# A change to a kernel

A Trainium2 kernel in raw Bass. Each change is traced through the code before it is run; then its result is given, and at the end why.

## The inputs

From the reference program:

~~~python
kernel_name = 'mk_conv_preact_d4_conv_nchw64_r2_4673d9'
~~~

The reference program's inputs, by name, type and shape:

~~~text
x: float32 [8, 32, 128, 128]
L0_conv_conv_w: float32 [32, 32, 3, 3]
L0_conv_conv_b: float32 [32]
L0_conv_bn_gamma: float32 [32]
L0_conv_bn_beta: float32 [32]
L0_conv_filt_x: float32 [1, 1, 3, 3]
L0_conv_filt_y: float32 [1, 1, 3, 3]
L1_conv_weight: float32 [32, 32, 3, 3]
L1_conv_bias: float32 [32]
L1_conv_op_w: float32 [81, 9]
L1_conv_op_b: float32 [81]
L2_conv_gate_w: float32 [1]
L2_conv_gate_b: float32 [1]
L3_conv_w1r: float32 [32, 32, 16, 16]
L3_conv_w1i: float32 [32, 32, 16, 16]
L3_conv_w2r: float32 [32, 32, 16, 16]
L3_conv_w2i: float32 [32, 32, 16, 16]
L3_conv_conv_w: float32 [32, 32, 3, 3]
L3_conv_conv_b: float32 [32]
~~~

## The kernel

This version passes the check below. Parts that the changes do not touch are left out, as marked.

~~~python
from contextlib import ExitStack
import concourse.bass as bass
from concourse import mybir
F32 = mybir.dt.float32
BF16 = mybir.dt.bfloat16
ALU = mybir.AluOpType
ACT = mybir.ActivationFunctionType
AX = mybir.AxisListType
B, C, H, W = 8, 32, 128, 128
P = 128
G = P // C
RB = H // G
PW = W + 2
CR = 4
CHUNKS = RB // CR
NPX = CR * W
TAPS = 9
STACKS = 3
COMBOS = 21
MODES = 16
KX = 2 * MODES
BIAS_ROWS = 3
# ... lines 23 to 27 left out
PR, PC = 3, 4
PIX = PR * PC
LANES = (PR + 2) * (PC + 2)
PHASES = PC + 2
NU = W // PC
HP = H + 1
ROWS = B * HP + 2
XROW = PHASES * NU * C
NROW = PHASES * NU
STEPS = TAPS * PIX
NV = 4
BLOCKS = -(-B * HP // (PR * 4 * NV))
FILL = 8
FILLS = -(-STEPS // FILL)
# ... lines 42 to 48 stand in the diff
HALVES = 2
YPW = W + 4
# ... lines 51 to 56 left out
NCONST = _at
def tap_pair(s, q):
# ... lines 59 to 61 left out
    return (8, k) if k < TAPS else None
def columns_of(m):
# ... lines 64 to 69 stand in the diff
    def __init__(self, eng, sem):
        self.eng, self.sem, self.n = eng, sem, 0
# ... lines 72 to 77 left out
def after(eng, sem, n):
    if n > 0:
        eng.wait_ge(sem, n)
def four_layers(nc, x, conv0_w, conv0_b, bn_gamma, bn_beta, filt_x, filt_y, conv1_w, mix1_w, conv1_b, op_rows,
# ... lines 82 to 84 left out
    xcl = dram("xcl", (ROWS, XROW))
    nimg = dram("nimg", (ROWS, NROW))
    op_dram = dram("op_dram", (TAPS, 1 + TAPS, TAPS, PC))
    w_dram = dram("w_dram", (C, STEPS * C))
# ... lines 89 to 95 left out
        return bass.AP(tensor=t, offset=(b * HP + 1) * n, ap=[[n, H], [1, n]])
    def separators(t, n):
        return bass.AP(tensor=t, offset=0, ap=[[HP * n, B + 1], [1, n]])
    def last_row(t, n):
        return bass.AP(tensor=t, offset=(ROWS - 1) * n, ap=[[n, 1], [1, n]])
# ... lines 101 to 104 left out
    with ExitStack() as ctx:
        def sb(name, shape, dt=F32):
            return ctx.enter_context(nc.sbuf_tensor(name, shape, dt))
        def once(name):
            return ctx.enter_context(nc.semaphore(name))
        counted = []
        def sem(name):
            counted.append(once(name))
# ... lines 113 to 119 stand in the diff
        bias = sb("bias", [P, 3])
        st = sb("st", [P, C, 6])
        dev = sb("dev", [P, C, 2])
        dev2 = sb("dev2", [P, C, 2])
        agg0 = sb("agg0", [P, 2])
        col0 = sb("col0", [P, 4])
        mu = sb("mu", [P, C])
# ... lines 127 to 143 left out
        r2 = sb("r2", [P, W])
# ... lines 145 to 147 left out
        gray = sb("gray", [P, W + 4])
        dog = sb("dog", [P, W + 2])
        ps = ctx.enter_context(nc.psum_tensor("ps", [P, 8, NPX], F32))
        def part(at, n, rows=P):
            return arena[0:rows, at:at + n]
        def planes(at, width=W):
            return part(at, C * width).rearrange("p (c w) -> p c w", c=C)
# ... lines 155 to 163 stand in the diff
            return part(at, XROW).rearrange("p (f u c) -> p f u c", f=PHASES, u=NU)
        xt = [planes(0), planes(22656)]
# ... lines 166 to 182 stand in the diff
        xn3 = [planes(12288), planes(20480)]
        cpad = [part(24576 + XSPAN * n, XSPAN).rearrange("p (r w) -> p r w", w=PW) for n in range(2)]
        lo3 = part(33416, 2 * G * NPX).rearrange("p (a g n) -> p a g n", a=2, g=G)
        z = part(37512, C * 2 * KX).rearrange("p (c r x) -> p c r x", c=C, r=2)
        cs = part(39560, 2 * 2 * 4 * MODES * B).rearrange("p (r t x y b) -> p r t x y b", r=2, t=2, x=4, y=MODES)
        crossed = part(41608, 2 * NPX).rearrange("p (a n) -> p a n", a=2)
        wm = part(8192, 4 * C * 64).rearrange("p (t k m) -> p t k m", t=2, k=2 * C)
# ... lines 190 to 195 left out
        def const(name, rows=P):
# ... lines 197 to 209 left out
        const_loaded, shift_loaded, par_loaded, zero_ready, init_done, w0_loaded = (once(n) for n in (
            "const_loaded", "shift_loaded", "par_loaded", "zero_ready", "init_done", "w0_loaded"))
        zero_made, zero_stored, op_taken, op_placed, op_loaded, mix_loaded, delta_ready, ends_zero = (once(n) for n in (
            "zero_made", "zero_stored", "op_taken", "op_placed", "op_loaded", "mix_loaded", "delta_ready", "ends_zero"))
        step = once("step")
        conv0_mm, conv0_evac, conv0_stat = (once(n) for n in ("conv0_mm", "conv0_evac", "conv0_stat"))
        x_loaded, y_stored = two("x_loaded"), two("y_stored")
        bn_dev, bn_mat, bn_ready = (once(n) for n in ("bn_dev", "bn_mat", "bn_ready"))
        xt_loaded, yt_loaded, x1_stored, xn1_stored, norm_stored = (two(n) for n in (
            "xt_loaded", "yt_loaded", "x1_stored", "xn1_stored", "norm_stored"))
        relu_main, relu_done, c5_mm, c3_mm, c3_sq, c5_used, c3_used = (once(n) for n in (
# ... lines 221 to 228 stand in the diff
            "x2_done", "gray_mm", "gray_done", "dog_mm", "dog_copy", "sob_mm", "sob_sq", "mag_sum", "mag_root", "att_tanh", "gain_done", "att_mul", "x3_done"))
        bands_ready, halo_ready, dfth_mm, dfth_copy, dftw_mm, dftw_copy, conv3_mm, conv3_evac = (once(n) for n in (
            "bands_ready", "halo_ready", "dfth_mm", "dfth_copy", "dftw_mm", "dftw_copy", "conv3_mm", "conv3_evac"))
        wm_loaded, spec_mm, spec_cross, spec_copy, spec_stored, spec_loaded = (once(n) for n in (
# ... lines 233 to 237 left out
            eng.nop(nofuse=True)
        block = ctx.enter_context(nc.Block())
# ... lines 240 to 249 stand in the diff
                for h0 in (0, H // 2):
                    sp.dma_start(tile[h0:h0 + H // 2, :, :], src[h0:h0 + H // 2]).then_inc(loaded, 16)
            def x_in(b):
                own = x[b].rearrange("c (g r) w -> g c (r w)", g=G)
                rows = x[b].rearrange("c (g r) w -> g c r w", g=G)
                for g in range(G):
                    sp.dma_start(raw[b % 2][C * g:C * g + C, :], own[g]).then_inc(x_loaded[b % 2], 16)
                for g in range(1, G):
                    sp.dma_start(halo[C * g:C * g + C, b % 2, 0, :], rows[g - 1, :, RB - 1, :]).then_inc(x_loaded[b % 2], 16)
                    sp.dma_start(halo[C * g - C:C * g, b % 2, 1, :], rows[g, :, 0, :]).then_inc(x_loaded[b % 2], 16)
            def zeros_out():
                sp.wait_ge(zero_made, 1)
                sp.dma_start(separators(xcl, XROW), zero[0:B + 1, :]).then_inc(zero_stored, 16)
                sp.dma_start(last_row(xcl, XROW), zero[0:1, :]).then_inc(zero_stored, 16)
                sp.dma_start(separators(nimg, NROW), zero[0:B + 1, 0:NROW]).then_inc(zero_stored, 16)
                sp.dma_start(last_row(nimg, NROW), zero[0:1, 0:NROW]).then_inc(zero_stored, 16)
                sp.dma_start(w_dram.ap(), zero[:, 0:STEPS * C]).then_inc(zero_stored, 16)
            def operator_in():
                for j in range(TAPS):
                    cols = slice(18 * P, 18 * P + TAPS * C) if j == 8 else slice(TAPS * P * (j // 4), TAPS * P * (j // 4 + 1))
                    rows = op_rows[BIAS_ROWS - 1:BIAS_ROWS + TAPS, cols]
                    if j == 8:
                        own = rows.rearrange("r (k c) -> r k c", c=C)[:, :, 0:PC]
                    else:
                        own = rows.rearrange("r (k q c) -> r k q c", q=4, c=C)[:, :, j % 4, 0:PC]
                    sp.dma_start(op_dram.ap()[j], own).then_inc(op_taken, 16)
            def place_tap(j):
                dy, dx = divmod(j, 3)
                for a in range(PR):
                    col = PC * a * C + (PC + 2) * (a + dy) + dx
                    for my in range(3):
                        lane = (PC + 2) * (a + my)
                        dst = bass.AP(tensor=w_dram, offset=lane * STEPS * C + col, ap=[[PIX * C, 3 * TAPS], [STEPS * C + C + 1, PC]])
                        src = op_dram.ap()[j, 1 + 3 * my:4 + 3 * my].rearrange("r k b -> (r k) b")
                        sp.dma_start(dst, src, allow_slow_non_contiguous=True).then_inc(op_placed, 16)
                    dst = bass.AP(tensor=w_dram, offset=LANES * STEPS * C + col, ap=[[PIX * C, TAPS], [C + 1, PC]])
                    sp.dma_start(dst, op_dram.ap()[j, 0], allow_slow_non_contiguous=True).then_inc(op_placed, 16)
            sp.dma_start(k[:, :], consts[:, 0:NCONST]).then_inc(const_loaded, 16)
# ... lines 288 to 291 left out
            for dst, src in ((fil[:, 0:TAPS], filt_x.partition_broadcast(P)), (fil[:, TAPS:], filt_y.partition_broadcast(P)),
                             (bias[:, 1:2], conv1_b), (bias[:, 2:3], conv3_b),
# ... lines 294 to 308 stand in the diff
                sp.wait_ge(gn0.out, b - 1)
                x_in(b)
# ... lines 311 to 314 left out
            sp.wait_ge(gn0.out, B)
            rows_in(yt[0], image(y_dram, 0), yt_loaded[0])
# ... lines 317 to 335 stand in the diff
                    dst = bass.AP(tensor=l1_dram, offset=first_row(m, q) * C * W, ap=[[W, C], [C * W, PR * n], [1, W]])
                    sp.dma_start(dst, stag[C * q:C * q + C, 0:n, :, :].rearrange("p n a w -> p (n a) w")).then_inc(l1_stored, 16)
            for h in range(B + 1):
# ... lines 339 to 345 left out
                sp.dma_start(x1_dram[h - 1], xt[par]).then_inc(x1_stored[par], 16)
# ... lines 347 to 350 left out
                sp.dma_start(image_rows(xcl, h - 1, XROW), xn1[par].rearrange("p f u c -> p (f u c)")).then_inc(xn1_stored[par], 16)
                if h + 1 < B:
                    sp.wait_ge(x1_stored[par], 16 * ((h - 1) // 2 + 1))
                    rows_in(xt[par], image(x, h + 1), xt_loaded[par])
                if h <= 3:
                    if h == 1:
# ... lines 357 to 375 stand in the diff
                sp.wait_ge(norm_stored[par], 16 * (B // 2))
                sp.wait_ge(x1_stored[par], 16 * (B // 2))
# ... lines 378 to 381 left out
            for m in range(BLOCKS):
                if m + 2 < BLOCKS:
                    sp.wait_ge(fill_mm, FILLS * (m + 1))
                    norms_in(m + 2)
                if m:
# ... lines 387 to 399 stand in the diff
            layer1_out(BLOCKS - 1)
            l1_in(1)
            sp.wait_ge(l1_stored, 64 * BLOCKS)
# ... lines 403 to 458 left out
            sp.dma_start(arena[0:KX, 8192:8192 + C * B * 2 * MODES], spec_dram.rearrange("x o m -> x (o m)")).then_inc(spec_loaded, 16)
# ... lines 460 to 475 left out
        def _(pe):
# ... lines 477 to 505 left out
            def conv0(b, half):
                pe.wait_ge(gn0.out, b + 1)
                after(pe, conv0_evac, 2 * b + half - 1)
                conv(w_conv0, xpad[b % 2], half, 4 * half).then_inc(conv0_mm, 1)
# ... lines 510 to 544 left out
            pe.wait_ge(op_loaded, 64)
            pe.wait_ge(mix_loaded, 16 * 4 * G)
# ... lines 547 to 600 stand in the diff
                for d in range(5):
                    m = pe.matmul(ps[:, 5, W:2 * W], dogm[:, d, :], gray[:, d:d + W], start=d == 0, stop=d == 4)
# ... lines 603 to 610 left out
            def dft_rows(t, n):
                pe.wait_ge(gn3.out, 4 * t + n + 1)
                after(pe, dfth_copy, 4 * t + n - 1)
                for c in range(QC * n, QC * n + QC):
                    at = 2 * KX * (c % QC)
                    m = pe.matmul(ps[:, 6 + n % 2, at:at + 2 * KX], xn3[t % 2][:, c, :], const("dft_h"), start=True, stop=True)
                m.then_inc(dfth_mm, 1)
            def dft_columns(t):
                pe.wait_ge(dfth_copy, 4 * (t + 1))
                after(pe, dftw_copy, 2 * t)
                for half in range(2):
                    for xx in range(4):
                        for q in range(4):
                            for r in range(2):
                                at = 256 + (4 * half + xx) * 2 * MODES
# ... lines 626 to 636 left out
            def conv3(t, half, taps):
                if taps[0] == 0:
                    if half == 0:
                        pe.wait_ge(halo_ready, t + 1)
                    after(pe, conv3_evac, 2 * t + half)
                m = conv(w_conv3, cpad[t % 2], half, 0, taps)
# ... lines 643 to 649 stand in the diff
                for n in range(4):
                    if t >= 2 and n < 2:
# ... lines 652 to 654 left out
                if 0 <= t < B:
                    after(pe, dftw_copy, 2 * t)
# ... lines 657 to 679 left out
            def mix_spectrum():
                for grp in range(4):
                    for m_ in range(KX):
                        x8, ky = 2 * grp + m_ // MODES, m_ % MODES
                        t, xx = divmod(x8, 4)
                        for q in range(4):
                            rows, at = slice(C * q, C * q + C), 2 * C * (q % 2)
# ... lines 687 to 697 left out
            with pe.Fori(0, B) as b:
# ... lines 699 to 709 left out
                for half in range(2):
# ... lines 711 to 715 left out
                    for c in range(16 * half, 16 * half + 16):
                        rows, at = slice(2 * C * (c % 2), 2 * C * (c % 2) + 2 * C), W * (c % 16 // 4)
# ... lines 718 to 720 left out
        def _(act):
            for q in range(G):
                for dx in range(3):
                    act.dma_start(w_conv0[C * q:C * q + C, :, dx, :], conv0_w[C * dx:C * dx + C, :, :]).then_inc(w0_loaded, 16)
# ... lines 725 to 751 left out
            def relu(h, q):
# ... lines 753 to 760 left out
                nc.scalar.copy(tile[:, :, 0:4], tile[:, :, W:YPW]).then_inc(relu_done, 1)
            def gradient(h, n):
                act.wait_ge(c3_mm, 8 * h + n + 1)
                after(act, c3_used, 8 * h + n - 1)
# ... lines 765 to 773 stand in the diff
                if h == 0:
                    act.wait_ge(ends_zero, 1)
                own = r2[:, :].rearrange("p (q u) -> p q u", q=PC)
                nc.scalar.activation(rn6[:, 1:1 + PC, :], own, ACT.Sqrt)
                nc.scalar.activation(rn6[:, 0, 1:NU], own[:, PC - 1, 0:NU - 1], ACT.Sqrt)
                nc.scalar.activation(rn6[:, PHASES - 1, 0:NU - 1], own[:, 0, 1:NU], ACT.Sqrt).then_inc(norm_root, 1)
# ... lines 780 to 804 left out
                        norm_roots(h - 1)
            def tanh_out(m, f):
# ... lines 807 to 833 stand in the diff
                    after(act, dftw_mm, t)
                nc.scalar.copy(z[:, QC * n:QC * n + QC, :, :].rearrange("p c r x -> p (c r x)"), ps[:, 6 + n % 2, :]).then_inc(dfth_copy, 1)
# ... lines 836 to 849 left out
            for t in range(-2, B + 1):
                if 0 <= t + 1 < B:
# ... lines 852 to 856 left out
                    nc.scalar.copy(gray[:, 2:W + 2], ps[:, 5, 0:W]).then_inc(gray_done, 1)
                if t >= 2:
                    conv3_out(t - 2, 1)
                if 0 <= t + 1 < B:
                    act.wait_ge(dog_mm, t + 2)
                    nc.scalar.copy(dog[:, 1:W + 1], ps[:, 5, W:2 * W]).then_inc(dog_copy, 1)
# ... lines 863 to 865 left out
                    nc.scalar.activation(rn[:, :], ps[:, 5, 3 * W:4 * W], ACT.Square).then_inc(sob_sq, 1)
# ... lines 867 to 876 left out
                if 0 <= t + 1 < B:
                    act.wait_ge(mag_root, t + 2)
                    nc.scalar.activation(r2[:, :], rn[:, :], ACT.Tanh, scale=gate_h[:, 0:1], bias=gate_h[:, 1:2]).then_inc(att_tanh, 1)
# ... lines 880 to 889 left out
            for grp in range(4):
                act.wait_ge(spec_mm, grp + 1)
                after(act, spec_copy, grp - 1)
                for q in range(4):
                    at = 2 * C * (q % 2) + C
# ... lines 895 to 899 left out
            with act.Fori(0, B) as b:
                act.wait_ge(idfth_mm, START + 2 * b)
                nc.scalar.copy(v2b, v2[:, :, bass.ds(b, 1), :].rearrange("p o b m -> p (o b) m")).then_inc(slice_done, 1)
                for half in range(2):
                    act.wait_ge(idfth_mm, START + 2 * b + half + 1)
                    act.wait_ge(idftw_mm, START + 2 * b)
                    for n in range(2):
                        m = nc.scalar.copy(u[:, 8 * half + 4 * n:8 * half + 4 * n + 4, :].rearrange("p a n -> p (a n)"), ps[:, 2 * half + n, :])
                    m.then_inc(idfth_copy, 1)
        @block.gpsimd
        def _(pool):
            for s in counted:
                pool.sem_inc(s, START)
            nc.gpsimd.memset(powers[:, :], -0.5)
# ... lines 914 to 919 stand in the diff
            pool.wait_ge(gn0.shifted, B + 1)
            nc.gpsimd.tensor_tensor(root[:, :], sd[:, :], powers[:, :], ALU.pow).then_inc(gn0.root, 1)
            for h in range(B):
                pool.wait_ge(gn1.out, 4 * (h + 1))
# ... lines 924 to 929 stand in the diff
                tile, l1 = xd[i % 3], ld_first if i == 0 else ld[i == 1]
                pool.wait_ge(xd_loaded[i % 3], 16 * (i // 3 + 1))
                pool.wait_ge(ld_loaded[i % 2], 32 * (i // 2 + 1))
                for q in range(4):
                    nc.gpsimd.tensor_tensor(quarter(tile, q), quarter(tile, q), quarter(l1, q), ALU.add).then_inc(x2_done, 1)
            tail_sum(0)
            tail_sum(1)
            for t in range(B):
# ... lines 938 to 943 left out
                for g in range(G):
                    above, own, below = (slice(C * (n % G), C * (n % G) + C) for n in (g - 1, g, g + 1))
# ... lines 946 to 949 left out
        def _(dve):
# ... lines 951 to 969 left out
            def group_shift(gn, n):
                dve.wait_ge(gn.var, n + 1)
                nc.vector.tensor_scalar(sd[:, :], ps[:, 4, 0:C], GN_EPS, None, ALU.add).then_inc(gn.shifted, 1)
# ... lines 973 to 985 left out
            def image_norm(b):
# ... lines 987 to 998 left out
                nc.vector.scalar_tensor_tensor(out=col0[:, 2:3], in0=col0[:, 1:2], scalar=col0[:, 1:2], in1=agg0[:, 1:2],
                                               op0=ALU.mult, op1=ALU.add).then_inc(gn0.dev, 1)
                dve.wait_ge(gn0.var, b + 1)
                nc.vector.tensor_scalar(col0[:, 3:4], ps[:, 5, 0:1], GN_EPS, None, ALU.add).then_inc(gn0.shifted, 1)
# ... lines 1003 to 1018 left out
            def operator_parts():
                nc.vector.memset(norms, 1.0)
                eye = const("eye_o")
                for tap in range(TAPS):
                    dy, dx = divmod(tap, 3)
                    for a in range(PR):
                        at, lane = PIX * tap + PC * a, (PC + 2) * (a + dy) + dx
# ... lines 1026 to 1042 left out
            def circulants(taps):
                dve.wait_ge(shift_loaded, 16 * (2 + 3 * G))
# ... lines 1045 to 1065 left out
            nc.vector.bn_aggr(bagg[:, :], bst[:, :, :].rearrange("p a s -> p (a s)")).then_inc(bn_dev, 1)
# ... lines 1067 to 1080 left out
            nc.vector.tensor_scalar(sd[:, :], ps[:, 1, C:2 * C], BN_EPS, None, ALU.add).then_inc(gn0.shifted, 1)
# ... lines 1082 to 1096 left out
            nc.vector.memset(rn6[:, PHASES - 1, NU - 1:NU], 0.0).then_inc(ends_zero, 1)
            def curvature(h, n):
                own = xt[h % 2][:, 4 * n:4 * n + 4, :].rearrange("p c w -> p (c w)")
# ... lines 1100 to 1102 left out
                nc.vector.tensor_tensor(own, own, ps[:, n % 2, :], ALU.add).then_inc(c5_used, 1)
                dve.wait_ge(c3_sq, 8 * h + n + 1)
                dve.wait_ge(c5_used, 8 * h + n + 1)
                nc.vector.tensor_tensor(own, own, sq[:, n % 2, :], ALU.add).then_inc(c3_used, 1)
# ... lines 1107 to 1110 left out
            def half_norm(h):
                dve.wait_ge(gn1.ready, h + 1)
                dve.wait_ge(xn1_stored[h % 2], 16 * (h // 2))
                for q in (2, 3):
                    for c in range(QC * q, QC * q + QC):
                        m = nc.vector.tensor_scalar(xn1[h % 2][:, 1:1 + PC, :, c].rearrange("p f u -> p u f"),
                                                    xt[h % 2][:, c, :].rearrange("p (u f) -> p u f", f=PC), rstd[:, gn1.slot + h % 2, c:c + 1],
                                                    nmr[:, gn1.slot + h % 2, c:c + 1], ALU.mult, ALU.add)
# ... lines 1119 to 1125 stand in the diff
                for n in range(8):
                    if n == 1 and h:
# ... lines 1128 to 1133 left out
                    if n in (4, 5) and h:
                        for q in (2 * n - 8, 2 * n - 7):
# ... lines 1136 to 1143 stand in the diff
                n = columns_of(m)
                dve.wait_ge(mix_mm, 2 * m + half + 1)
                if half == 0:
# ... lines 1147 to 1167 stand in the diff
                    dve.wait_ge(x2_done, 4 * i + q + 1)
                    m = group_stats(xd[i % 3], QC * q, QC)
                m.then_inc(gn2.stats, 1)
            def attend(i):
# ... lines 1172 to 1176 left out
                for q in range(4):
                    dve.wait_ge(att_mul, 4 * i + q + 1)
                    nc.vector.tensor_tensor(quarter(tile, q), quarter(tile, q), quarter(gated, q), ALU.add).then_inc(x3_done, 1)
# ... lines 1180 to 1183 left out
            def magnitude(i):
                dve.wait_ge(sob_sq, i + 1)
                after(dve, att_mul, 4 * i)
                nc.vector.scalar_tensor_tensor(out=ra[:, :], in0=r2[:, :], scalar=MAG_EPS, in1=rn[:, :], op0=ALU.add, op1=ALU.add).then_inc(mag_sum, 1)
            def attention(i):
                dve.wait_ge(att_tanh, i + 1)
                nc.vector.tensor_scalar(ra[:, :], r2[:, :], 0.5, 1.5, ALU.mult, ALU.add).then_inc(gain_done, 1)
            def bands(i):
                rows = xn3[i % 2].rearrange("p c w -> p w c")
# ... lines 1193 to 1197 left out
                nc.vector.transpose(out_[:, PW - 1:PW, :], rows[:, 0:1, :]).then_inc(bands_ready, 1)
# ... lines 1199 to 1220 left out
            for grp in range(4):
                dve.wait_ge(spec_cross, grp + 1)
                for q in range(4):
                    at = 2 * C * (q % 2)
                    real, imag = (tile.rearrange("p (x y r b) -> p r x b y", x=2, r=2, b=B)
                                  for tile in (ps[at:at + C, 4 * (q // 2) + grp, :], crossed[C * q:C * q + C, grp % 2, :]))
                    own = ys[C * q:C * q + C, 2 * grp:2 * grp + 2, :, :]
# ... lines 1228 to 1286 left out
def kernel(**inputs):
# ... lines 1288 to 1295 left out
    for s in range(COMBOS):
        for q in range(4):
            if tap_pair(s, q) is None:
                continue
            j, kk = tap_pair(s, q)
# ... lines 1301 to 1325 left out
~~~

## The check

Each version is built for the chip and then run in the instruction-level simulator with its race detector on. The run must end, and the outputs must be finite and agree with the reference within bounds. A version can fail by a data race, a semaphore race, a deadlock, NaN or inf, wrong values, a read of memory that it has not written, or a refusal by the build. The simulator fills memory that was never written with NaN and refuses most reads of bytes that still belong to an earlier tile.

## Change 1, to the kernel above

~~~diff
--- before.py
+++ after.py
@@ -42,7 +42,10 @@
 UG = 4
 HALF_U = NU // 2
 MAINS = 2 * NU // UG
-FILL_AFTER = {2: (0, 1), 3: (2,), 4: (3, 4), 5: (5,), 6: (6, 7), 7: (8,), 10: (9, 10), 11: (11, 12), 12: (13,)}
+FILL_AFTER = {0: (0,), 2: (1, 2), 3: (3,), 4: (4,), 5: (5,), 6: (6,), 7: (7,), 8: (8,), 10: (9, 10), 11: (11,), 12: (12,), 13: (13,)}
+PIECES_D = (3, 7, 11, 15)
+T2 = 2 * C
+MIX_BANK = 4
 QC = C // 4
 XROWS = RB + 2
 XSPAN = XROWS * PW
@@ -64,6 +67,19 @@
     return min(NV, (B * HP // PR - 4 * NV * m) // 4)
 def first_row(m, q):
     return PR * (4 * NV * m + columns_of(m) * q)
+def pieces(m):
+    return [i for i in range(MAINS) if columns_of(m) == NV or i // 4 % 2 == 0]
+def mains(m, i):
+    return MAINS * m + len([n for n in pieces(m) if n < i])
+def copies(m, i):
+    by_d = len(PIECES_D) * m + len([n for n in pieces(m) if n < i and n in PIECES_D])
+    return mains(m, i) - by_d, by_d
+def piece_before(m, i, n):
+    at = mains(m, i) - n
+    m = min(at // MAINS, BLOCKS - 1)
+    return m, pieces(m)[at - MAINS * m]
+def fill_bank(f):
+    return MIX_BANK + 2 * ((f + 1) % 2)
 def fill_steps(f):
     return min(FILL, STEPS - FILL * f) // 2
 class Ticks:
@@ -113,7 +129,7 @@
             return counted[-1]
         def two(name, make=once):
             return [make(name + "0"), make(name + "1")]
-        arena = sb("arena", [P, 48160])
+        arena = sb("arena", [P, 48300])
         k = sb("k", [P, NCONST])
         ident = sb("ident", [P, P])
         w_conv3 = sb("w_conv3", [P, 3, 3, C])
@@ -155,9 +171,9 @@
         raw = [part(12288, 4096), part(16384, 4096)]
         xpad = [part(20480 + XSPAN * n, XSPAN).rearrange("p (r w) -> p r w", w=PW) for n in range(2)]
         ylo = part(29320, 2 * G * NPX).rearrange("p (a g n) -> p a g n", a=2, g=G)
-        shift = part(39560, 5 * P).rearrange("p (a n) -> p a n", a=5)
-        bst = part(40200, B * CHUNKS * 6).rearrange("p (n s) -> p n s", s=6)
-        w_conv0 = part(40584, 9 * C).rearrange("p (y x c) -> p y x c", y=3, x=3)
+        shift = part(46764, 5 * P).rearrange("p (a n) -> p a n", a=5)
+        bst = part(47404, B * CHUNKS * 6).rearrange("p (n s) -> p n s", s=6)
+        w_conv0 = part(47788, 9 * C).rearrange("p (y x c) -> p y x c", y=3, x=3)
         zero = part(33416, XROW, C)
         halo = part(11776, 4 * W).rearrange("p (a e w) -> p a e w", a=2, e=2)
         def phases(at):
@@ -166,17 +182,17 @@
         yt = [planes(4096), planes(8192)]
         yp = [planes(12288, YPW), planes(26752, YPW)]
         xn1 = [phases(16512), phases(30976)]
-        sqr = part(37120, 4096).rearrange("p (q u c) -> p q u c", q=PC, u=NU)
-        sq = part(41216, 2 * NPX).rearrange("p (a n) -> p a n", a=2)
-        circ = part(42240, 8 * P).rearrange("p (a n) -> p a n", a=8)
-        ops = [part(at, STEPS * NV * NU) for at in (0, 20992)]
-        xs = [part(16896 + 2048 * n, NV * HALF_U * C).rearrange("p (n u c) -> p n u c", n=NV, u=HALF_U) for n in range(2)]
-        ysb = part(34816, 4 * HALF_U * STEPS).rearrange("p (q u s) -> p q u s", q=4, u=HALF_U)
-        stag = part(41728, NV * PR * W).rearrange("p (n a w) -> p n a w", n=NV, a=PR)
-        w_op = part(43264, STEPS * C).rearrange("p (s l) -> p s l", l=C)
-        norms = part(46720, 2 * 4 * NV * NU).rearrange("p (a n) -> p a n", a=2)
-        delta = part(47744, STEPS)
-        w_mix = part(47852, TAPS * C).rearrange("p (k o) -> p k o", o=C)
+        sqr = part(37120, 2048).rearrange("p (q u c) -> p q u c", q=2, u=NU)
+        sq = part(39168, 2 * NPX).rearrange("p (a n) -> p a n", a=2)
+        circ = part(40192, 8 * P).rearrange("p (a n) -> p a n", a=8)
+        w_op = part(0, STEPS * T2).rearrange("p (s l) -> p s l", l=T2)
+        ops = [part(at, STEPS * NV * NU) for at in (6912, 20736)]
+        ysb = part(34560, 4 * HALF_U * STEPS).rearrange("p (t h u s) -> p t h u s", t=2, h=2, u=HALF_U)
+        delta = part(41472, STEPS)
+        norms = part(41580, 2 * 2 * NV * NU).rearrange("p (a t n) -> p a t n", a=2, t=2)
+        w_mix = part(42092, TAPS * T2).rearrange("p (k o) -> p k o", o=T2)
+        xs = part(42668, NV * HALF_U * T2).rearrange("p (e j u c) -> p e j u c", e=2, j=2, c=T2)
+        stag = part(46764, NV * PR * W).rearrange("p (n a w) -> p n a w", n=NV, a=PR)
         xd = [planes(8192), planes(0), planes(4096)]
         ld = [planes(16384), planes(28996)]
         ld_first = planes(12288)
@@ -221,8 +237,9 @@
             "relu_main", "relu_done", "c5_mm", "c3_mm", "c3_sq", "c5_used", "c3_used"))
         edge_done, norm_sq, norm_sum, norm_root = (once(n) for n in ("edge_done", "norm_sq", "norm_sum", "norm_root"))
         xs_loaded, norms_loaded = (two(n) for n in ("xs_loaded", "norms_loaded"))
-        fill_mm, fill_tanh, op_done, main_mm, main_out, mix_mm, mix_out, l1_stored = (once(n) for n in (
-            "fill_mm", "fill_tanh", "op_done", "main_mm", "main_out", "mix_mm", "mix_out", "l1_stored"))
+        fill_mm, fill_tanh, op_done, main_mm, main_out_a, main_out_d, mix_mm, mix_out, l1_stored = (once(n) for n in (
+            "fill_mm", "fill_tanh", "op_done", "main_mm", "main_out_a", "main_out_d", "mix_mm", "mix_out", "l1_stored"))
+        op_zero, tiles_zero = once("op_zero"), once("tiles_zero")
         xd_loaded, x3_stored = ([once(f"{n}{i}") for i in range(3)] for n in ("xd_loaded", "x3_stored"))
         ld_loaded, l3_stored = two("ld_loaded"), two("l3_stored")
         x2_done, gray_mm, gray_done, dog_mm, dog_copy, sob_mm, sob_sq, mag_sum, mag_root, att_tanh, gain_done, att_mul, x3_done = (once(n) for n in (
@@ -240,10 +257,10 @@
         PARS = 8
         ZEROS = 5
         PLACED = TAPS * PR * 4
-        FILL_BANK = MIX_BANK = 4
         def op_steps(m, f):
             n = columns_of(m) * NU
-            return ops[m % 2][:, FILL * f * n:(FILL * f + 2 * fill_steps(f)) * n]
+            own = ops[m % 2][:, 0:STEPS * n].rearrange("p (x s) -> p x s", s=STEPS)
+            return own[:, :, FILL * f:FILL * f + 2 * fill_steps(f)]
         @block.sync
         def _(sp):
             def rows_in(tile, src, loaded):
@@ -294,15 +311,16 @@
                              (gam[:, 0:C], bn_gamma.partition_broadcast(P)), (gam[:, C:2 * C], bn_beta.partition_broadcast(P)),
                              (gate[:, 0:1], gate_w.partition_broadcast(P)), (gate[:, 1:2], gate_b.partition_broadcast(P))):
                 sp.dma_start(dst, src).then_inc(par_loaded, 16)
-            sp.dma_start(arena[:, 39560:39560 + 5 * P], consts[:, NCONST:NCONST + 5 * P]).then_inc(shift_loaded, 16)
+            sp.dma_start(arena[:, 46764:46764 + 5 * P], consts[:, NCONST:NCONST + 5 * P]).then_inc(shift_loaded, 16)
             sp.dma_start(ident[:, :], consts[:, NCONST:NCONST + P]).then_inc(shift_loaded, 16)
             for q in range(G):
                 for dx in range(3):
                     sp.dma_start(w_conv3[C * q:C * q + C, :, dx, :], conv3_w[C * dx:C * dx + C, :, :]).then_inc(shift_loaded, 16)
+            sp.wait_ge(tiles_zero, 1)
             for q in range(G):
                 for j in range(4):
                     n = (TAPS - j + 3) // 4
-                    sp.dma_start(w_mix[C * q:C * q + C, j::4, :], conv1_w[C * j:C * j + C, 0:n, :]).then_inc(mix_loaded, 16)
+                    sp.dma_start(w_mix[C * q:C * q + C, j::4, C * (q % 2):C * (q % 2) + C], conv1_w[C * j:C * j + C, 0:n, :]).then_inc(mix_loaded, 16)
             operator_in()
             zeros_out()
             for b in range(2, B):
@@ -317,19 +335,19 @@
             rows_in(yt[1], image(y_dram, 1), yt_loaded[1])
             rows_in(xt[1], image(x, 1), xt_loaded[1])
             def norms_in(m):
-                n = 4 * columns_of(m)
-                rows = bass.AP(tensor=nimg, offset=first_row(m, 0) * NROW, ap=[[NU, LANES], [PR * NROW, n], [1, NU]])
-                for r in range(4):
-                    dst = norms[C * r:C * r + LANES, m % 2, 0:n * NU].rearrange("p (n u) -> p n u", u=NU)
-                    sp.dma_start(dst, rows).then_inc(norms_loaded[m % 2], 16)
-            def pixels_in(g):
-                m, half = divmod(g, 2)
                 n = columns_of(m)
+                for g in range(4):
+                    for t in range(2):
+                        rows = bass.AP(tensor=nimg, offset=first_row(m, 2 * t + g % 2) * NROW, ap=[[NU, LANES], [PR * NROW, n], [1, NU]])
+                        dst = norms[C * g:C * g + LANES, m % 2, t, 0:n * NU].rearrange("p (n u) -> p n u", u=NU)
+                        sp.dma_start(dst, rows).then_inc(norms_loaded[m % 2], 16)
+            def pixels_in(m, half, e):
                 for q in range(4):
-                    src = bass.AP(tensor=xcl, offset=first_row(m, q) * XROW + HALF_U * C * half,
-                                  ap=[[NU * C, LANES], [PR * XROW, n], [1, HALF_U * C]])
-                    dst = xs[half][C * q:C * q + LANES, 0:n, :, :].rearrange("p n u c -> p n (u c)")
-                    sp.dma_start(dst, src).then_inc(xs_loaded[half], 16)
+                    for j in range(2):
+                        src = bass.AP(tensor=xcl, offset=(first_row(m, q) + PR * (2 * e + j)) * XROW + HALF_U * C * half,
+                                      ap=[[NU * C, LANES], [C, HALF_U], [1, C]])
+                        dst = xs[C * q:C * q + LANES, e, j, :, C * (q % 2):C * (q % 2) + C]
+                        sp.dma_start(dst, src).then_inc(xs_loaded[e], 16)
             def layer1_out(m):
                 n = columns_of(m)
                 for q in range(4):
@@ -357,19 +375,18 @@
                         sp.wait_ge(op_taken, 16 * TAPS)
                     for j in range(3 * (h - 1), 3 * h):
                         place_tap(j)
-                if h == 5:
-                    sp.wait_ge(op_placed, 16 * PLACED)
-                    for r in range(4):
-                        sp.dma_start(w_op[C * r:C * r + C, :, :].rearrange("p s l -> p (s l)"), w_dram.ap()).then_inc(op_loaded, 16)
-                if h == B - 1:
+                if h == 4:
                     sp.wait_ge(norm_stored[0], 16)
                     norms_in(0)
                     norms_in(1)
+                    for sub in range(2):
+                        pixels_in(0, 0, sub)
+                if h == B - 1:
+                    sp.wait_ge(op_placed, 16 * PLACED)
+                    sp.wait_ge(op_zero, 1)
+                    for r in range(4):
+                        sp.dma_start(w_op[C * r:C * r + C, :, C * (r % 2):C * (r % 2) + C], w_dram.ap().rearrange("l (s c) -> l s c", c=C)).then_inc(op_loaded, 16)
                 sp.wait_ge(norm_root, h)
-                if h == B - 1:
-                    sp.wait_ge(xn1_stored[0], 16 * (B // 2))
-                    pixels_in(0)
-                    pixels_in(1)
                 sp.dma_start(image_rows(nimg, h - 1, NROW), rn6[:, :, :].rearrange("p f u -> p (f u)")).then_inc(norm_stored[par], 16)
             for par in range(2):
                 sp.wait_ge(xn1_stored[par], 16 * (B // 2))
@@ -387,13 +404,16 @@
                     sp.wait_ge(mix_out, 2 * m)
                     layer1_out(m - 1)
                 for half in range(2):
-                    if m + 1 < BLOCKS:
-                        sp.wait_ge(main_mm, MAINS * m + MAINS // 2 * (half + 1))
-                        pixels_in(2 * m + 2 + half)
+                    for sub in range(2):
+                        if m + half < BLOCKS and (sub == 0 or columns_of(m + half) == NV):
+                            sp.wait_ge(main_mm, mains(m, 8 * half + 4 * sub + 4))
+                            pixels_in(m + half, 1 - half, sub)
                 if m == BLOCKS - 2:
+                    sp.wait_ge(main_mm, MAINS * (BLOCKS - 1))
                     sp.wait_ge(l1_stored, 64 * (BLOCKS // 2))
                     x1_in(0)
                     l1_in(0)
+                    sp.wait_ge(fill_mm, FILLS * BLOCKS)
                     x1_in(1)
                     x1_in(2)
             sp.wait_ge(mix_out, 2 * BLOCKS)
@@ -547,54 +567,65 @@
             def fill_op(m, f, mixes):
                 n, sub = columns_of(m) * NU, fill_steps(f)
                 if f == 0:
-                    pe.wait_ge(norms_loaded[m % 2], 64 * (m // 2 + 1))
+                    pe.wait_ge(norms_loaded[m % 2], 128 * (m // 2 + 1))
                 after(pe, fill_tanh, FILLS * m + f - 1)
-                after(pe, mix_out, mixes)
+                if fill_bank(f) == MIX_BANK:
+                    after(pe, mix_out, mixes)
                 for i in range(sub):
                     for e in range(2):
-                        r = 2 * (f % 2) + e
-                        for q in range(4):
-                            mm = pe.matmul(ps[C * q:C * q + C, FILL_BANK + r, P * i:P * i + n], w_op[C * r:C * r + LANES + 1, FILL * f + sub * e + i, :],
-                                           norms[C * r:C * r + LANES + 1, m % 2, n * q:n * q + n], start=True, stop=True)
+                        for t in range(2):
+                            mm = pe.matmul(ps[T2 * t:T2 * t + T2, fill_bank(f) + e, P * i:P * i + n],
+                                           w_op[T2 * e:T2 * e + C + LANES + 1, FILL * f + sub * e + i, :],
+                                           norms[T2 * e:T2 * e + C + LANES + 1, m % 2, t, 0:n], start=True, stop=True)
                 mm.then_inc(fill_mm, 1)
             def main_op(m, i):
-                n = columns_of(m)
+                n, e = columns_of(m), i // 4 % 2
+                bank = 2 * (mains(m, i) % 2)
                 if i == 0:
                     pe.wait_ge(op_done, FILLS * (m + 1))
-                if i % (MAINS // 2) == 0:
-                    pe.wait_ge(xs_loaded[2 * i // MAINS], 64 * (m + 1))
-                after(pe, main_out, MAINS * m + i - 1)
-                own = ops[m % 2][:, 0:STEPS * n * NU].rearrange("p (s x) -> p s x", s=STEPS)
+                if i % 4 == 0:
+                    pe.wait_ge(xs_loaded[e], 128 * (2 * m + i // 8 + 1))
+                if mains(m, i) >= 2:
+                    at, last = piece_before(m, i, 2)
+                    by_a, by_d = copies(at, last + 1)
+                    if last in PIECES_D:
+                        pe.wait_ge(main_out_d, by_d)
+                    else:
+                        pe.wait_ge(main_out_a, by_a)
+                own = ops[m % 2][:, 0:STEPS * n * NU].rearrange("p (x s) -> p s x", s=STEPS)
                 for uu in range(UG):
-                    u = UG * (i // 2) + uu
-                    for v in range(n):
-                        for q in (2 * (i % 2), 2 * (i % 2) + 1):
-                            mm = pe.matmul(ps[C * v:C * v + C, q, STEPS * uu:STEPS * uu + STEPS], xs[u // HALF_U][C * q:C * q + LANES, v, u % HALF_U, :],
-                                           own[C * q:C * q + LANES, :, NU * v + u], start=True, stop=True)
+                    u = UG * (i % 4) + uu
+                    for j in range(2):
+                        for t in range(2):
+                            mm = pe.matmul(ps[T2 * j:T2 * j + T2, bank + t, STEPS * uu:STEPS * uu + STEPS],
+                                           xs[T2 * t:T2 * t + C + LANES, e, j, u, :],
+                                           own[T2 * t:T2 * t + C + LANES, :, NU * (2 * e + j) + HALF_U * (i // 8) + u], start=True, stop=True)
                 mm.then_inc(main_mm, 1)
             def mix_op(m, half, fills):
                 n = columns_of(m)
-                pe.wait_ge(main_out, MAINS * m + MAINS // 2 * (half + 1))
+                by_a, by_d = copies(m, MAINS // 2 * (half + 1))
+                pe.wait_ge(main_out_a, by_a)
+                pe.wait_ge(main_out_d, by_d)
                 pe.wait_ge(fill_tanh, fills)
                 after(pe, mix_out, 2 * m + half)
                 for kk in range(TAPS):
-                    for q in range(4):
-                        for v in range(n):
-                            mm = pe.matmul(ps[C * q:C * q + C, MIX_BANK + v, 0:HALF_U * PIX], w_mix[C * v:C * v + C, kk, :],
-                                           ysb[C * v:C * v + C, q, :, PIX * kk:PIX * kk + PIX], start=kk == 0, stop=kk == TAPS - 1)
+                    for t in range(2):
+                        for j in range(2):
+                            mm = pe.matmul(ps[T2 * t:T2 * t + T2, MIX_BANK + j, 0:n // 2 * HALF_U * PIX], w_mix[T2 * j:T2 * j + T2, kk, :],
+                                           ysb[T2 * j:T2 * j + T2, t, 0:n // 2, :, PIX * kk:PIX * kk + PIX], start=kk == 0, stop=kk == TAPS - 1)
                 mm.then_inc(mix_mm, 1)
             for f in range(FILLS):
                 fill_op(0, f, 0)
             for m in range(BLOCKS):
-                for i in range(MAINS):
+                for i in pieces(m):
                     main_op(m, i)
+                    if m + 1 < BLOCKS:
+                        for f in FILL_AFTER.get(i, ()):
+                            fill_op(m + 1, f, 2 * m + (i > MAINS // 2))
                     if i == 0 and m:
                         mix_op(m - 1, 1, FILLS * (m + 1))
                     if i == MAINS // 2:
-                        mix_op(m, 0, FILLS * (m + 1) + (9 if m + 1 < BLOCKS else 0))
-                    if m + 1 < BLOCKS:
-                        for f in FILL_AFTER.get(i, ()):
-                            fill_op(m + 1, f, 2 * m + (i > MAINS // 2))
+                        mix_op(m, 0, FILLS * (m + 1) + (8 if m + 1 < BLOCKS else 0))
             mix_op(BLOCKS - 1, 1, FILLS * BLOCKS)
             def blur(t):
                 pe.wait_ge(gray_done, t + 1)
@@ -643,7 +674,9 @@
                 if taps[-1] == TAPS - 1:
                     m.then_inc(conv3_mm, 1)
             pe.wait_ge(shift_loaded, 16 * (2 + 3 * G))
-            pe.wait_ge(main_out, MAINS * BLOCKS)
+            by_a, by_d = copies(BLOCKS - 1, MAINS)
+            pe.wait_ge(main_out_a, by_a)
+            pe.wait_ge(main_out_d, by_d)
             pe.wait_ge(mix_out, 2 * BLOCKS)
             TAP_PARTS = ((0, 1, 2), (3, 4, 5), (6, 7, 8))
             for t in range(-2, B + 1):
@@ -765,9 +798,9 @@
                 nc.scalar.activation(sq[:, n % 2, :], ps[:, 2 + n % 2, :], ACT.Square).then_inc(c3_sq, 1)
             def squares(h, q):
                 if q == 0:
-                    after(act, norm_sum, 4 * h)
                     act.wait_ge(gn1.out, 4 * (h + 1))
-                nc.scalar.activation(sqr[:, q, :, :], xn1[h % 2][:, 1 + q, :, :], ACT.Square).then_inc(norm_sq, 1)
+                after(act, norm_sum, 4 * h + q - 1)
+                nc.scalar.activation(sqr[:, q % 2, :, :], xn1[h % 2][:, 1 + q, :, :], ACT.Square).then_inc(norm_sq, 1)
             def norm_roots(h):
                 act.wait_ge(norm_sum, 4 * (h + 1))
                 after(act, norm_stored[(h - 1) % 2], 16 * ((h - 1) // 2 + 1))
@@ -807,27 +840,28 @@
                 n, sub = columns_of(m) * NU, fill_steps(f)
                 act.wait_ge(fill_mm, FILLS * m + f + 1)
                 after(act, main_mm, MAINS * (m - 1))
-                raw_op = ps[:, FILL_BANK + 2 * (f % 2):FILL_BANK + 2 * (f % 2) + 2, 0:P * sub].rearrange("p a (s x) -> p a s x", x=P)[:, :, :, 0:n]
-                nc.scalar.activation(op_steps(m, f).rearrange("p (a s x) -> p a s x", a=2, s=sub), raw_op, ACT.Tanh).then_inc(fill_tanh, 1)
+                raw_op = ps[:, fill_bank(f):fill_bank(f) + 2, 0:P * sub].rearrange("p a (s x) -> p a s x", x=P)[:, :, :, 0:n]
+                nc.scalar.activation(op_steps(m, f).rearrange("p x (a s) -> p a s x", a=2), raw_op, ACT.Tanh).then_inc(fill_tanh, 1)
             def products_out(m, i):
-                n = columns_of(m)
-                act.wait_ge(main_mm, MAINS * m + i + 1)
-                if i % (MAINS // 2) == 0:
-                    after(act, mix_mm, 2 * m + 2 * i // MAINS)
-                q, u = 2 * (i % 2), UG * (i // 2) % HALF_U
-                nc.scalar.copy(ysb[0:C * n, q:q + 2, u:u + UG, :].rearrange("p q u s -> p q (u s)"),
-                               ps[0:C * n, q:q + 2, 0:UG * STEPS]).then_inc(main_out, 1)
+                e, bank = i // 4 % 2, 2 * (mains(m, i) % 2)
+                act.wait_ge(main_mm, mains(m, i) + 1)
+                after(act, mix_mm, 2 * m + 2 * i // MAINS)
+                u = UG * (i % 4)
+                nc.scalar.copy(ysb[:, :, e, u:u + UG, :].rearrange("p t u s -> p t (u s)"), ps[:, bank:bank + 2, 0:UG * STEPS]).then_inc(main_out_a, 1)
             for f in range(FILLS):
                 tanh_out(0, f)
             for par in range(2):
                 act.wait_ge(xn1_stored[par], 16 * (B // 2))
                 act.wait_ge(x1_stored[par], 16 * (B // 2))
             for m in range(BLOCKS):
-                for i in range(MAINS):
-                    products_out(m, i)
-                    if m + 1 < BLOCKS:
-                        for f in FILL_AFTER.get(i, ()):
-                            tanh_out(m + 1, f)
+                for i in pieces(m):
+                    steps = FILL_AFTER.get(i, ()) if m + 1 < BLOCKS else ()
+                    for f in steps if i % 8 == 0 else ():
+                        tanh_out(m + 1, f)
+                    if i not in PIECES_D:
+                        products_out(m, i)
+                    for f in steps if i % 8 else ():
+                        tanh_out(m + 1, f)
             def dft_out(t, n):
                 act.wait_ge(dfth_mm, 4 * t + n + 1)
                 if n == 0:
@@ -914,6 +948,8 @@
             nc.gpsimd.memset(bsm[:, 6:7], 0.0).then_inc(init_done, 1)
             pool.wait_ge(init_done, 1)
             nc.gpsimd.memset(zero, 0.0).then_inc(zero_made, 1)
+            nc.gpsimd.memset(w_mix, 0.0)
+            nc.gpsimd.memset(xs, 0.0).then_inc(tiles_zero, 1)
             for b in range(B):
                 pool.wait_ge(gn0.shifted, b + 1)
                 nc.gpsimd.tensor_tensor(col0[:, 3:4], col0[:, 3:4], powers[:, 0:1], ALU.pow).then_inc(gn0.root, 1)
@@ -924,6 +960,9 @@
                 tile = xn1[h % 2]
                 nc.gpsimd.tensor_copy(tile[:, 0, 1:NU, :], tile[:, PC, 0:NU - 1, :])
                 nc.gpsimd.tensor_copy(tile[:, PHASES - 1, 0:NU - 1, :], tile[:, 1, 1:NU, :]).then_inc(edge_done, 1)
+                if h == B - 2:
+                    pool.wait_ge(x1_stored[0], 16 * (B // 2))
+                    nc.gpsimd.memset(w_op, 0.0).then_inc(op_zero, 1)
             def quarter(tile, q):
                 return tile[:, QC * q:QC * q + QC, :]
             def tail_sum(i):
@@ -1119,7 +1158,7 @@
                     m.then_inc(gn1.out, 1)
             def channel_sums(h, q):
                 dve.wait_ge(norm_sq, 4 * h + q + 1)
-                nc.vector.tensor_reduce(r2[:, NU * q:NU * q + NU], sqr[:, q, :, :], AX.X, ALU.add).then_inc(norm_sum, 1)
+                nc.vector.tensor_reduce(r2[:, NU * q:NU * q + NU], sqr[:, q % 2, :, :], AX.X, ALU.add).then_inc(norm_sum, 1)
             for h in range(B + 1):
                 if h:
                     group_deviations(gn1, h - 1, t)
@@ -1136,8 +1175,8 @@
                             channel_sums(h - 1, q)
             def add_delta(m, f):
                 n, steps = columns_of(m) * NU, 2 * fill_steps(f)
-                own = op_steps(m, f).rearrange("p (s x) -> p s x", s=steps)
-                d = delta[:, FILL * f:FILL * f + steps].rearrange("p (s x) -> p s x", x=1).to_broadcast([P, steps, n])
+                own = op_steps(m, f)
+                d = delta[:, FILL * f:FILL * f + steps].rearrange("p (x s) -> p x s", x=1).to_broadcast([P, n, steps])
                 dve.wait_ge(fill_tanh, FILLS * m + f + 1)
                 nc.vector.tensor_tensor(own, own, d, ALU.add).then_inc(op_done, 1)
             def mixed_out(m, half):
@@ -1147,21 +1186,30 @@
                     after(dve, l1_stored, 64 * m)
                 cols = W // 2
                 for v in range(n):
+                    at = HALF_U * PIX * (v // 2)
                     own = stag[:, v, :, cols * half:cols * half + cols].rearrange("p a (u b) -> p u a b", b=PC)
-                    mixed = ps[:, MIX_BANK + v, 0:HALF_U * PIX].rearrange("p (u a b) -> p u a b", a=PR, b=PC)
+                    mixed = ps[:, MIX_BANK + v % 2, at:at + HALF_U * PIX].rearrange("p (u a b) -> p u a b", a=PR, b=PC)
                     done = nc.vector.tensor_scalar(own, mixed, bias[:, 1:2], None, ALU.add)
                 done.then_inc(mix_out, 1)
+            def products_out(m, i):
+                e, bank = i // 4 % 2, 2 * (mains(m, i) % 2)
+                dve.wait_ge(main_mm, mains(m, i) + 1)
+                after(dve, mix_mm, 2 * m + 2 * i // MAINS)
+                u = UG * (i % 4)
+                nc.vector.tensor_copy(ysb[:, :, e, u:u + UG, :].rearrange("p t u s -> p t (u s)"), ps[:, bank:bank + 2, 0:UG * STEPS]).then_inc(main_out_d, 1)
             for f in range(FILLS):
                 add_delta(0, f)
             for m in range(BLOCKS):
-                for i in range(MAINS):
+                for i in pieces(m):
+                    if i in PIECES_D:
+                        products_out(m, i)
+                    if m + 1 < BLOCKS:
+                        for f in FILL_AFTER.get(i, ()):
+                            add_delta(m + 1, f)
                     if i == 0 and m:
                         mixed_out(m - 1, 1)
                     if i == MAINS // 2:
                         mixed_out(m, 0)
-                    if m + 1 < BLOCKS:
-                        for f in FILL_AFTER.get(i, ()):
-                            add_delta(m + 1, f)
             mixed_out(BLOCKS - 1, 1)
             def tail_stats(i):
                 for q in range(4):
~~~

### Trace

1. The diff, hunk by hunk:
- Constants and helpers: `FILL_AFTER` is respread. `PIECES_D`, `T2`=64, `pieces`, `mains`, `copies`, `piece_before` and `fill_bank` are new.
- Arena: 48160 to 48300 floats. `shift`, `bst`, `w_conv0` move to 46764. `sqr` shrinks to two slots. `sq`, `circ`, `w_op`, `ops`, `ysb`, `delta`, `norms`, `w_mix`, `xs`, `stag` move.
- Semaphores: `main_out_a`, `main_out_d`, `op_zero`, `tiles_zero`. `op_steps` is strided.
- SP: `tiles_zero` wait, new `norms_in`/`pixels_in`, loads moved to h=4 and h=7, the `xn1_stored[0]` wait dropped, tail waits added.
- PE: 64-row, 64-column fills, mains and mixes. ACT: `squares`, `tanh_out`, `products_out`. Pool: three memsets. DVE: `channel_sums`, `add_delta`, `mixed_out`, its own `products_out`.

2. Space. BLOCKS=22, STEPS=108, and `columns_of(21)`=2. `w_op` 0–6912, `ops` 6912–20736 and 20736–34560, `ysb` to 41472, `delta` to 41580, `norms` to 42092, `w_mix` to 42668, `xs` to 46764, `stag` to 48300. These are contiguous and disjoint. Growth is 560 bytes per partition. The early `w_conv0` ends at 48076.

3. Early writes. Pool zeroes 42092–46764 during the first phase. The printed early tiles there (`zero` to 39560, `shift` from 46764) and the h-loop tiles (`circ` 40192–41216) stay clear. SP waits `tiles_zero` before the `w_mix` loads, and later `pixels_in` follow on SP. One increment on the second memset covers both, since each Pool core takes its share in order and completion joins all cores.

4. Are gap rows read unwritten? Mains read 62 rows from 64t, including rows 30 and 31. `xs` was zeroed whole there. `ops` gets the tanh of `w_op` columns 30–31, whose rows come from the zeroed `w_dram`, plus `delta`. Fills read 63 rows: `norms` row 30 is 1.0 from the memset, the bias row, and row 31 meets a zero row. The off-diagonal halves of `w_op` are zeroed by Pool and those of `w_mix` too. All are written.

5. Values. A fill puts q=2t+g%2 on partition 64t+32(g%2). A main reads `NU*(2e+j)+HALF_U*(i//8)+u` and writes partitions 64j+32(q%2)+c, bank t. The mix turns that into bank 4+j, columns 192e, partition 32q. `mixed_out` reads bank 4+v%2 at 192*(v//2). These agree; widths 432 and 384 fit a 512-float bank. Row tiles go to different banks in all three (e, t, j).

6. Counts. `norms_in` gives 8·16=128 and the wait is 128(m//2+1). `pixels_in` gives 128 and the wait is 128(2m+i//8+1). SP refills e=0 after `mains(m,4)` and `mains(m,12)`, e=1 after 8 and 16. For m=21 the pieces are 0–3 and 8–11, and sub 1 is skipped on both sides. Total mains are 344, and `copies(21,16)` ends at 258 and 86.

7. PSUM reuse. Main i waits for the copy two pieces earlier: i=5 waits on piece 3 through `main_out_d`. Even f uses banks 6–7, odd f banks 4–5. The mix at i=8 follows fills 0–8 and waits for tanh through f=7, so the last odd fill is read. Odd f=9 at i=10 waits `mix_out` 2m+1. The mix after i=0 follows only f=0, in banks 6–7.

8. Deadlock across blocks. ACT at i=0 does tanh f=0, then `products_out(m,0)` waits `mix_mm` 2m. PE issues that mix after main 0 and fill 0, and it needs only block m−1 copies, earlier tanhs and `mixed_out(m-1,0)`. At i=8 ACT again does the tanh first, and the mix needs copies 0–7, with 3 and 7 from DVE before its `mixed_out(m,0)`. SP issues `pixels_in(m,1,0)` after `mix_out` 2m and four mains, before main 8 needs it. No cycle appears.

9. `w_op` memset over `xt[0]` and `yt[0]`. Pool at h=6 waits `gn1.out` 28 and `x1_stored[0]` 64. SP issues the image 6 store at h=7 before its `op_zero` wait, and the edge copies precede the memset. Image 8 does not exist, so no later load lands. Ordered, no cycle.

10. Early loads at h=4. `pixels_in(0,0,·)` reads the first separator row and image 0 rows only, to about row 49. Is image 0's xcl store finished? SP passed `norm_root` 3, which needs image 2's `gn1.out`, which needs ACT's `normalise` of image 2, which waited `xn1_stored[0]` 16. `norm_roots(1)` likewise waited `norm_stored[0]` 16 before image 2's store. Both closed.

11. Dropped wait. `ops[0]` now overlaps `xn1[0]` at 16512–20736, and `tanh_out(0,0)` strides over all of it. ACT waits `xn1_stored[0]` only afterwards. What orders image 6's xcl store? ACT's `norm_roots(7)` waits `norm_stored[0]` 64, whose last store SP issued after that xcl store; both span 128 partitions. The `w_op` loads behind `op_loaded` 64 also come later, 32 partitions each, 16 engines. The Trainium skill's DMA page says the semaphore increment is strongly ordered and lands only after every earlier write from that engine, so the full count means the xcl store's reads are done. This holds on the chip; a detector counting only a DMA's own semaphore would object.

12. First `ysb` and `ops[1]` writes. ACT passes both `xn1_stored` waits before piece 0. DVE's piece 3 needs main 3, which needs ACT's piece 1 copy, so it follows too.

13. `sqr` with two slots: `squares(h,2)` waits `norm_sum` 4h+1, from DVE at n=4 of the next h. ACT's placement of `squares` among gradients is left out, so a stall there cannot be settled from the printed lines.

14. Tail. `xd[0]` and `ld_first` load after 336 mains, with `ops[0]` done. `xd[1]` and `xd[2]` over `w_op` wait for all 308 fills.

15. Weighing: no certain fault is found. The riskiest access is ACT's first tanh over `xn1[0]`, closed by `after(act, norm_stored[(h - 1) % 2], 16 * ((h - 1) // 2 + 1))` with the strongly ordered increment. A race report there ranks second, the unseen `squares` placement third. The forecast is a pass.

Verdict before the run: it passes the check (chance of passing: 62 in 100).

### Result

The version passed the check. It also gave the right result on a Trainium2 chip.

## Why change 1 passed

A near version failed with a data race:

~~~text
RaceCondition: Single-core race (core 0)
WRITE(arena) without proper synchronization with prior op READ(arena) which is PE instruction #14383, but this WRITE is only synchronized with PE instructions through #14366. The current op is SDMA packets on HWDGE queue of SP (qSPDynamicHW) engines 0,1,2,3,4,5,6,7,8,9,10,11,12,13,14,15 (#1239 on engine 0).
Prior Instruction I-17460 :  PE Matmult wait:S[main_out_a]>=249 out=[dt.float32@ps_set:[[4096, 64], [1, 108]]] in=[dt.float32@arena_set+15552:[[48300, 62], [1, 108]], dt.float32@arena_set+44716:[[48300, 62], [1, 64]]] start_tensor_calc=True stop_tensor_calc=True tile_size=(64, 64) tile_position=(0, 0) 
[cut]
~~~

From that version to this one:

~~~diff
--- before.py
+++ after.py
@@ -410,4 +410,5 @@
                             pixels_in(m + half, 1 - half, sub)
                 if m == BLOCKS - 2:
+                    sp.wait_ge(main_mm, MAINS * (BLOCKS - 1))
                     sp.wait_ge(l1_stored, 64 * (BLOCKS // 2))
                     x1_in(0)
~~~

The weak place is the SP tail at block 20 (`BLOCKS`=22). Before the change, the `pixels_in` wait at block 20 reached 336 for `half`=1 whatever the next block's width. Now the sub-1 wait stands behind `columns_of(m + half) == NV`. Block 21 has two columns, so the last refill wait is `mains(20, 12)`=332, and pieces 12–15 of block 20 are uncovered.

The passing version adds `sp.wait_ge(main_mm, MAINS * (BLOCKS - 1))`, which is 336, before `x1_in(0)` and `l1_in(0)`. The near version lacks only that line.

Its message fits exactly. `main_out_a>=249` is piece 12 of block 20. Address 15552 is 6912+108·80, in `ops[0]`, and 44716 is the e=1 half of `xs`. Cover ends at #14366 and the read is #14383, 17 on: the 16 matmuls of fill 11, then the first of piece 12.

The write is likely `l1_in(0)` into `ld_first` (12288–16384). Pieces 12–15 read `ops[0]` only from 15552 up, above `xd[0]`. The rule, shown by the message, is that a DMA overwriting SBUF must wait for its last matmul reader.

The trace in hindsight. The forecast was right. Step 14 decided it: "xd[0] and ld_first load after 336 mains" is the line that the near version lacks. Step 6 saw sub 1 skipped for block 21 but did not connect it with this wait, and step 15 ranked another access as riskiest.

Step 5 is false in "bank t": a main writes `bank + t`, with `bank` 0 or 2, so odd-numbered mains use banks 2 and 3. Nothing else there depends on it.

The pass settles step 11's doubt for the simulator: it reported no race there, though the run does not show whether it counted `norm_stored[0]` 64, `op_loaded` 64 or another wait. Step 13 rested on left-out lines for the placement of `squares`; the run did not stall.

To carry over. When a refill wait is made conditional on a short last block, check whether it also guarded a later overwrite of another buffer, and recount the last wait value before that overwrite.
